# A change to a kernel

A Trainium2 kernel in raw Bass. Each change is traced through the code before it is run; then its result is given, and at the end why.

## The inputs

The reference program's inputs, by name, type and shape:

~~~text
x: float32 [128, 32, 512]
cond_512: float32 [128, 64]
L0_cond_weights: float32 [4, 32, 32, 3]
L0_cond_biases: float32 [4, 32]
L0_cond_mod_w: float32 [4, 32, 64]
L0_cond_mod_b: float32 [4, 32]
L0_ffn_w_gate_up: float32 [2752, 512]
L0_ffn_w_down: float32 [512, 1376]
L1_cond_weights: float32 [4, 32, 32, 3]
L1_cond_biases: float32 [4, 32]
L1_cond_mod_w: float32 [4, 32, 64]
L1_cond_mod_b: float32 [4, 32]
L1_ffn_up: float32 [16, 32, 128]
L1_ffn_down: float32 [16, 128, 32]
L1_ffn_perm: int32 [512]
~~~

## The kernel

This version passes the check below. Parts that the changes do not touch are left out, as marked.

~~~python
from contextlib import ExitStack
import numpy as np
import concourse.bass as bass
from concourse import mybir
F32 = mybir.dt.float32
F32R = mybir.dt.float32r
I32 = mybir.dt.int32
ALU = mybir.AluOpType
ACT = mybir.ActivationFunctionType
BATCH, CH, LEN = 128, 32, 512
P = 128
J = 4
NBLK = LEN // J
STYLE = 64
KT = 3
LAYERS = 4
# ... lines 17 to 19 left out
TB = 16
TOK = TB * CH
TURNS = BATCH // TB
GB = 4
GROUPS = BATCH // GB
SUBS = TB // GB
HB = TB // 2
HN = HB * CH
INNER = NBLK - 2
TQ, TL, TU = 5, 7, 9
# ... lines 30 to 33 left out
HEADS, HM = 16, 128
HPQ = P // CH
SEG = 3
NX, N1, NY, NZ, NV, NVB = 12, 10, 17, 14, 12, 9
# ... lines 38 to 49 left out
class Sems:
    def __init__(self, ctx, nc, L):
        def sem(name):
            return ctx.enter_context(nc.semaphore(f"{name}_{L}"))
        self.style_in = sem("style_in")
        self.lift_in = sem("lift_in")
        self.net_in = sem("net_in")
# ... lines 57 to 63 left out
        self.piece_hi = sem("piece_hi")
        self.piece_lo = sem("piece_lo")
# ... lines 66 to 69 left out
        self.out_done = [sem(f"out_done{s}") for s in range(SUBS)]
# ... lines 71 to 76 left out
        self.kept = sem("kept")
        self.first_ready = sem("first_ready")
# ... lines 79 to 81 left out
        if L == 0:
            self.res_end_in = sem("res_end_in")
            self.second_ready = sem("second_ready")
            self.mul_done = sem("mul_done")
            self.high_done = sem("high_done")
            self.hid_ready = sem("hid_ready")
# ... lines 88 to 93 stand in the diff
            self.t_high = sem("t_high")
            self.t_ready = sem("t_ready")
            self.sum_ready = sem("sum_ready")
            self.y_high = sem("y_high")
            self.y_ready = sem("y_ready")
OUT0 = 1
E_DMAS = J * J
STEPS = 6
# ... lines 102 to 104 left out
class NetSteps:
    def __init__(self, g0, groups, vec_before, net_before):
# ... lines 107 to 110 left out
        self.before = vec_before
        self.x = self.before + 3
        self.one = self.x + 2 * n1 + 2
        self.y = self.one + 4 * n1 + 2
# ... lines 115 to 125 left out
def build(nc, d, out):
# ... lines 127 to 132 left out
    MM = nc.tensor.matmul
    V = nc.vector
    with ExitStack() as top:
        def sb(name, shape, dt=F32, c=top):
            return c.enter_context(nc.sbuf_tensor(name, shape, dt))
        bank = [top.enter_context(nc.psum_tensor(f"bank{i}", [P, 512], F32)) for i in range(8)]
# ... lines 139 to 145 left out
        tg = sb("tg", [P, NTAB, GROUPS])
        bt = sb("bt", [P, 3, GROUPS])
        modb = sb("modb", [P, LAYERS])
        bias = sb("bias", [P, LAYERS])
        w2r = sb("w2r", [P, KT, CH])
# ... lines 151 to 162 stand in the diff
        rows = sb("rows", [2 * SEG, SUBS, 512], F32R)
        pick = sb("pick", [2 * SEG, P], F32R)
        with ExitStack() as place:
            sb("before_e", [P, (2 * J + 1) * TOK - 2 * SEG * P], F32, place)
            mid_e = sb("mid_e", [P, 2 * SEG * P], F32R, place)
        taps_e = sb("taps_e", [P, WINDOWS, TOK])
        xin = sb("xin", [P, TB, NBLK])
        a4 = sb("a4", [KT * CH, TOK])
        r0_h1b = sb("r0_h1b", [P, HN])
# ... lines 172 to 178 stand in the diff
        fb = middle[:, 0:2048]
        pick_raw = a4[0:2 * SEG, 0:P]
        def by_layer(v):
            return v.rearrange("p (l n) -> p l n", l=LAYERS)
        sj, dj, va = (by_layer(fa[:, n:n + 512]) for n in (0, 512, 1024))
# ... lines 184 to 186 left out
        wio = fb[0:CH, 640:1024].rearrange("p (l k o) -> p l k o", l=LAYERS, k=KT)
        wsq = fb[0:CH, 1024:1536].rearrange("p (l r o) -> p l r o", l=LAYERS, r=J)
        tab2 = by_layer(fb[:, 1536:2048])
        class Link:
# ... lines 191 to 196 left out
            def at(self, step):
                assert self.done == step, (self.done, step)
        def load_styles(sp, L):
            S = sems[L]
            for dst, src in ((cond, d["cond"]), (modw, d["modw"][L]), (wio, d["wio"][L]),
                             (modb[:], d["modb"][L])):
                sp.dma_start(dst, src).then_inc(S.style_in, 16)
# ... lines 204 to 211 stand in the diff
            q.dma_start(a4[:], a4_dram[L].rearrange("b o -> (b o)")[bass.ds(t * TOK, TOK)]
                        .partition_broadcast(KT * CH)).then_inc(sems[L].a4_in, 16)
        def spread(sp, L, hh):
            for g in range(J):
                tiles = 3 if g == 0 else 2
                for j in range(J):
                    sp.dma_start(taps_e[CH * j:CH * (j + 1), g + j:g + j + J * (tiles - 1) + 1:J,
                                        hh * HN:(hh + 1) * HN],
                                 h3[CH * g:CH * (g + 1), 0:tiles, :]).then_inc(sems[L].e_in[hh], 16)
        def style_products(pe, L, b):
            pe.wait_ge(sems[L].style_in, 16 * N_STYLE)
            for l in range(LAYERS):
                last = MM(b[:, l * BATCH:(l + 1) * BATCH], modw[:, l, :], cond, start=True, stop=True)
            last.then_inc(sems[L].prods, 1)
        def style_sums(pe, L, b):
            pe.wait_ge(sems[L].vec, STEP_SQ)
            for l in range(LAYERS):
                last = MM(b[:, l * BATCH:(l + 1) * BATCH], wsq[:, l, :, :].rearrange("p r o -> p (r o)"),
                          sq[:, l, :], start=True, stop=True)
            last.then_inc(sems[L].prods, 1)
        def style_flip(pe, L, b):
            pe.wait_ge(sems[L].vec, STEP_TAB)
            pe.wait_ge(sems[L].lift_in, 16 * N_LIFT)
            nc.tensor.transpose(b[:, 0:CH], tab2[0:CH, 0, :], ident[0:CH, 0:CH]).then_inc(sems[L].prods, 1)
# ... lines 236 to 269 left out
        def style_factors_3(dve, L, link, b):
# ... lines 271 to 275 left out
            for lift, which, p0, m in ((lift2a[:], 0, 0, P), (lift2b, 1, 3 * CH, CH)):
                t = h1a[p0:p0 + m, 0:TL * CH].rearrange("p (a b) -> p a b", a=TL)
                for k in range(KT):
                    w = w2r[p0:p0 + m, k, :].unsqueeze(1).to_broadcast([m, TL, CH])
                    f = coef[p0:p0 + m, which, k, :].unsqueeze(2).to_broadcast([m, TL, CH])
# ... lines 281 to 286 left out
        def style_factors_4(dve, L, link):
            for r in range(GB):
                q = slice(CH * r, CH * (r + 1))
                link(V.tensor_copy(tg[q, 0:D3, :], tab[q, :, r::GB]))
                link(V.tensor_copy(tg[q, D3:NTAB, :], tab2[q, :, r::GB]))
            for n, f in enumerate((D1, S2, S3)):
                link(V.tensor_scalar(bt[:, n, :], tg[:, f, :], bias[:, n:n + 1], None, ALU.mult))
        def step(pe, L, t, n, banks):
            S = sems[L]
            a, b = banks
            hh, st = divmod(n, 3)
            if n > 0:
                pe.wait_ge(S.kept, STEPS * t + n)
            if st == 0:
                pe.wait_ge(S.seed, 4 * t + 2 * (hh + 1))
                MM(a[:, 0:HN], lift1[:, 0:P], r0, start=True, stop=True)
# ... lines 303 to 316 stand in the diff
            f = tab[0:KT * CH, A3, bass.ds(t * TB + hh * HB, HB)].unsqueeze(2).to_broadcast([KT * CH, HB, CH])
            w = w4[:].unsqueeze(1).to_broadcast([KT * CH, HB, CH])
            V.tensor_tensor(r0.rearrange("p (b o) -> p b o", b=HB), w, f, ALU.mult).then_inc(S.seed, 1)
            dve.wait_ge(S.a4_in, 16 * t + 16)
            dve.wait_ge(S.seed, 4 * t + 2 * hh + 1)
            V.tensor_tensor(r0, r0, a4[:, hh * HN:(hh + 1) * HN], ALU.mult).then_inc(S.seed, 1)
        def keep(dve, L, t, n, banks):
            S = sems[L]
            a, b = banks
            hh, st = divmod(n, 3)
            dve.wait_ge(S.lifted, STEPS * t + n + 1)
# ... lines 328 to 334 stand in the diff
                last = V.tensor_tensor(dst.rearrange("p (b o) -> p b o", b=HB),
                                       src[0:m, at:at + HN].rearrange("p (b o) -> p b o", b=HB), f, ALU.mult)
            last.then_inc(S.kept, 1)
            if n == 0:
                first_matrix(dve, L, t, 1)
        def net_tiles(steps, one, two, ta, bd, e, banks, net_in):
            G = steps.groups
            wide = G * SEG
            def view(t, n):
                return t[:, 0:wide * n].rearrange("p (g s n) -> p g s n", g=G, s=SEG)
            return {"nx": view(one, NX), "n1": view(two, N1), "ny": view(one, NY), "nz": view(two, NZ),
                    "nv": view(one, NV), "nvb": view(two, NVB), "ta": ta, "view": view,
                    "no": ta[:, 0:SEG * G * J].rearrange("p (s j g) -> p s g j", s=SEG, j=J),
                    "bd": bd.rearrange("p (l n) -> p l n", n=P),
                    "e": e.rearrange("p (r s n) -> p r s n", r=2, s=SEG),
                    "steps": steps, "banks": banks, "net_in": net_in}
        def net_products(pe, L, T, stage):
            S = sems[L]
            bd, at = T["bd"], T["steps"]
            G = at.groups
            banks = T["banks"][stage]
            def taps(dst, l, ks, moving):
                for n, (k, src) in enumerate(zip(ks, moving)):
                    last = MM(dst, bd[:, l * KT + k, :], src, start=(n == 0), stop=(n == len(ks) - 1))
                last.then_inc(S.net, 1)
# ... lines 360 to 363 left out
            if stage == 1:
                pe.wait_ge(S.net_in, T["net_in"])
# ... lines 366 to 368 left out
            if stage == 2:
                pe.wait_ge(S.vec, at.one)
# ... lines 371 to 381 left out
            if stage == 5:
                pe.wait_ge(S.vec, at.o)
                for s in range(SEG):
                    last = nc.tensor.transpose(banks[0][0:G * J, s * P:(s + 1) * P],
                                               T["ta"][:, s * G * J:(s + 1) * G * J], ident[:])
                last.then_inc(S.net, 1)
        def net_values(dve, L, T, link, stage):
            S = sems[L]
            at = T["steps"]
            G = at.groups
            own = slice(at.g0, at.g0 + G)
# ... lines 393 to 409 left out
            if stage == 0:
                link.at(at.before)
                if L == 0:
                    dve.wait_ge(S.net_in, 32)
                else:
                    dve.wait_ge(sems[0].ends_kept, at.g0 + G)
# ... lines 416 to 462 left out
        def net_left(pe, L, T, stage):
            at = T["steps"]
            pe.wait_ge(sems[L].vec, (at.x, at.one, at.y, at.v, at.o, at.edge)[stage])
        def store_edges(sp, L, T, stored):
            at = T["steps"]
            sp.wait_ge(sems[L].vec, at.edge)
            G = at.groups
# ... lines 470 to 484 left out
        def load_res(sp, L, t, s, res):
            NR = res.shape[1]
            x_rows = x_of[L].rearrange("b c j n -> (b c) (j n)")
            sp.dma_start(res[:, s % NR, :], x_rows[bass.ds(t * TOK + s * P, P), :]).then_inc(sems[L].res_in[s % NR], 16)
        def store_out(sp, L, t, s, res):
# ... lines 490 to 492 left out
            sp.dma_start(y_rows[bass.ds(t * TOK + s * P, P), :], res[:, s % NR, :]).then_inc(sems[L].out_done[s % NR], 16)
        def reload_res(sp, L, t, s, res):
# ... lines 495 to 497 left out
            sp.wait_ge(sems[L].out_done[s % NR], 16 * (SUBS // NR * t + s // NR + 1))
            load_res(sp, L, *((t, s + NR) if s + NR < SUBS else (t + 1, s + NR - SUBS)), res)
        def sync_turn(sp, L, t, res, edges=None):
# ... lines 501 to 505 left out
            for hh in range(2):
                sp.wait_ge(S.kept, STEPS * t + STEPS + 3 * (hh + 1))
# ... lines 508 to 513 left out
        def convolve(pe, L, t, zero_rows=None):
# ... lines 515 to 518 left out
            for g in range(SUBS):
# ... lines 520 to 523 left out
                for bb in range(GB):
                    b = GB * g + bb
                    dst = bank[g][0:INNER, P * bb:P * (bb + 1)].rearrange("p (j o) -> p j o", j=J)
                    for s in (-1, 0, 1):
                        last = MM(dst, xin[:, b, 1 + s:1 + s + INNER],
                                  taps_e[:, J * (1 - s):J * (2 - s), CH * b:CH * (b + 1)],
                                  start=False, stop=(bb == GB - 1 and s == 1 and zero_rows is None))
                if zero_rows is None:
                    last.then_inc(S.conv_ready, 1)
            if zero_rows is not None:
                pe.wait_ge(S.rows_in, 16 * J * t + 16 * J)
                for g in range(SUBS):
                    MM(bank[g][:, :], pick[:], rows[:, g, :], start=False, stop=True).then_inc(S.conv_ready, 1)
        def three(dst, w_hi, w_lo, m_hi, m_lo, first, final):
            MM(dst, w_hi, m_hi, start=first, stop=False)
            MM(dst, w_hi, m_lo, start=False, stop=False)
            return MM(dst, w_lo, m_hi, start=False, stop=final)
        def z_view(z, g):
            return z[:, :, P * g:P * (g + 1)].rearrange("p j (b o) -> p b j o", b=GB)
        def z_bank(g):
            return bank[g][:, :].rearrange("p (b j o) -> p b j o", b=GB, j=J)
        def z_high_parts(act, L, t, z_hi):
            for g in range(SUBS):
                act.wait_ge(sems[L].conv_ready, SUBS * t + g + 1)
                nc.scalar.activation(z_view(z_hi, g), z_bank(g), ACT.Copy).then_inc(sems[L].z_high, 1)
        def z_low_parts(dve, L, t, z_hi, z_lo):
            for g in range(SUBS):
                dve.wait_ge(sems[L].z_high, SUBS * t + g + 1)
                V.tensor_tensor(z_view(z_lo, g), z_bank(g), z_view(z_hi, g).bitcast(F32),
                                ALU.subtract).then_inc(sems[L].z_ready, 1)
        def add_residual(dve, L, t, res, banks, end=None):
# ... lines 555 to 559 left out
                    dve.wait_ge(S.res_end_in, 16)
                    V.tensor_tensor(end[:, s % 2, :], banks[s][:, :], end[:, s % 2, :], ALU.add).then_inc(S.out_ready, 1)
                    continue
                dve.wait_ge(S.res_in[s % NR], 16 * (SUBS // NR * t + s // NR + 1))
                V.tensor_tensor(res[:, s % NR, :], banks[s][:, :], res[:, s % NR, :], ALU.add).then_inc(S.out_ready, 1)
# ... lines 565 to 583 stand in the diff
            dn_lo = sb("dn_lo", [P, NF, LEN], F32R, ctx)
            hid = sb("hid", [P, 2, TOK], F32, ctx)
            res = sb("res0", [P, 2, TOK], F32, ctx)
            with ExitStack() as pre:
                wide = GROUPS * SEG
                two, ta, bd = (sb(f"net_{n}_0", [P, w], F32, pre)[:] for n, w in
                               (("two", wide * NZ), ("ta", wide * NZ), ("bd", LAYERS * KT * P)))
                e = sb("net_e_0", [P, 2 * SEG * P], F32R, pre)[:]
                T = net_tiles(NetSteps(0, GROUPS, STEP_STYLED, 0), before_rows[:], two, ta, bd, e,
                              {1: bank[0:2], 2: (bank[2], bank[3], bank[6], bank[7]), 3: bank[0:4],
                               4: bank[6:7], 5: bank[7:8]}, 32)
            with ExitStack() as place:
                res_end = sb("res_end", [P, 2, TOK], F32, place)
            z_hi = sb("z_hi_0", [P, J, TOK], F32R, ctx)
            z_lo = sb("z_lo_0", [P, J, TOK], F32R, ctx)
            hid_hi = sb("hid_hi", [P, 2, TOK], F32R, ctx)
            hid_lo = sb("hid_lo", [P, 2, TOK], F32R, ctx)
# ... lines 601 to 607 left out
            def pair(c):
                return bank[2 * (c % 2)], bank[2 * (c % 2) + 1]
            BRIDGE = {1: {1: ("style", 0)}, 2: {1: ("style", 1)}, 3: {1: ("style", 2)}, 4: {1: ("net", 1)},
                      5: {0: ("net", 2)}, 6: {0: ("step", 0), 1: ("step", 1)}, 7: {0: ("net", 3)},
# ... lines 612 to 622 left out
            with nc.Block() as block:
                @block.sync
                def _(sp):
# ... lines 626 to 628 left out
                    sp.dma_start(xe1[:], d["xe0"]).then_inc(S.net_in, 16)
                    sp.dma_start(T["bd"], d["bd"][0]).then_inc(S.net_in, 16)
# ... lines 631 to 638 left out
                    for hh in range(2):
                        sp.wait_ge(S.kept, 3 * (hh + 1))
# ... lines 641 to 643 left out
                    sp.wait_ge(S.piece_lo, len(pieces))
# ... lines 645 to 649 left out
                    sp.wait_ge(S.conv_ready, SUBS * TURNS)
                    load_styles(sp, 1)
                    load_lifts(sp, 1)
                    sp.dma_start(T1["bd"], d["bd"][1]).then_inc(N.net_in, 16)
                    sp.wait_ge(N.vec, STEP_A4)
                    sp.dma_start(a4_dram[1], a4t[:]).then_inc(N.a4_out, 16)
                    sp.wait_ge(N.a4_out, 16)
# ... lines 657 to 660 left out
                    sp.wait_ge(N.kept, 3)
                    spread(sp, 1, 0)
                    sp.wait_ge(S.second_ready, NF * TURNS)
# ... lines 664 to 666 left out
                    sp.wait_ge(N.kept, 6)
# ... lines 668 to 671 left out
                def _(pool):
                    for i, (src, hi, lo) in enumerate(pieces):
# ... lines 674 to 677 left out
                        pool.wait_ge(S.piece_hi, i + 1)
                        nc.gpsimd.tensor_tensor(lo, raw, hi.bitcast(F32), ALU.subtract).then_inc(S.piece_lo, 1)
                    def keep_ends(t, s, tile):
# ... lines 681 to 683 left out
                        for e, n0 in ((0, 0), (1, NBLK - 2)):
                            last = nc.gpsimd.tensor_copy(ends[:, 0, e, :].rearrange("p (n j) -> p n j", j=J),
                                                         tile[:, n0:n0 + 2, :])
                        last.then_inc(S.ends_kept, 1)
# ... lines 688 to 693 left out
                def _(pe):
                    def gate_up(t, c, between=None):
# ... lines 696 to 698 left out
                        for which, ready in ((0, S.first_ready), (1, S.second_ready)):
# ... lines 700 to 703 left out
                            for j in range(J):
                                last = three(dst, gu_hi[:, j, col:col + m], gu_lo[:, j, col:col + m],
                                             z_hi[:, j, :], z_lo[:, j, :], j == 0, j == J - 1)
                            last.then_inc(ready, 1)
                    def down(t, c):
                        i0, m = FCH[c]
                        pe.wait_ge(S.hid_ready, NF * t + c + 1)
                        for s in range(SUBS):
                            hi = hid_hi[0:m, c % 2, P * s:P * (s + 1)]
                            lo = hid_lo[0:m, c % 2, P * s:P * (s + 1)]
                            last = three(bank[4 + s][:, :], hi, lo, dn_hi[0:m, c, :], dn_lo[0:m, c, :],
                                         c == 0, c == NF - 1)
                            if c == NF - 1:
                                last.then_inc(S.acc_ready, 1)
                        if c < NF - 1:
                            last.then_inc(S.down_done, 1)
# ... lines 720 to 729 left out
                    def bridge_left(c):
                        for kind, n in BRIDGE.get(c, {}).values():
                            if kind == "style":
                                pe.wait_ge(N.vec, (STEP_SQ, STEP_SUMS, STEP_A4)[n])
                            if kind == "net":
                                net_left(pe, 1, T1, n)
                            if kind == "step":
                                pe.wait_ge(N.kept, n + 1)
                    def turn(t, more):
# ... lines 739 to 742 left out
                        for c in range(NF):
                            if more and 2 <= c <= STEPS:
                                pe.wait_ge(S.kept, STEPS * t + STEPS + c)
# ... lines 746 to 757 left out
                            if c == 1 and more:
                                pe.wait_ge(S.kept, STEPS * t + STEPS + 1)
# ... lines 760 to 770 left out
                    first = (bank[4], bank[5])
# ... lines 772 to 787 left out
                    pe.wait_ge(S.piece_lo, len(pieces))
# ... lines 789 to 792 left out
                def _(act):
# ... lines 794 to 799 left out
                    nc.scalar.activation(pick[:], pick_raw, ACT.Copy).then_inc(pick_ready, 1)
                    style_root(act, 0)
                    for i, (src, hi, lo) in enumerate(pieces):
                        act.wait_ge(S.piece_in[i % 4], 16 * (i // 4 + 1))
                        nc.scalar.activation(hi, places[i % 4][0:hi.shape[0], 0:hi.shape[1]],
                                             ACT.Copy).then_inc(S.piece_hi, 1)
                        if i >= 1 and i + 3 < len(pieces):
                            act.wait_ge(S.piece_lo, i)
                            load_piece(i + 3)
                    act.wait_ge(zeroed, 1)
                    nc.scalar.activation(zero_rows, taps_e[CH:CH + 2 * SEG, 0, :], ACT.Copy).then_inc(zeros_ready, 1)
                    def turn(t, more):
                        if more:
# ... lines 813 to 815 left out
                        for c in range(NF):
                            m = FCH[c][1]
                            act.wait_ge(S.first_ready, NF * t + c + 1)
                            if c >= 2:
                                act.wait_ge(S.hid_ready, NF * t + c - 1)
                            nc.scalar.activation(hid[0:m, c % 2, :], pair(c)[0][0:m, :], ACT.Silu).then_inc(S.act_done, 1)
                            if not more and c == 2:
                                style_root(act, 1)
                    with act.Fori(0, TURNS - 1) as t:
                        turn(t, True)
                    turn(TURNS - 1, False)
                    act.wait_ge(S.second_ready, NF * TURNS)
                    for dst, src in ((prow_i[:], d["perm_row"].partition_broadcast(P)), (pcol_i[:], d["perm_col"]),
# ... lines 829 to 834 stand in the diff
                    link = Link(dve, S.vec)
                    style_factors_1(dve, 0, link, bank[0])
                    style_factors_2(dve, 0, link, bank[1])
                    style_factors_3(dve, 0, link, bank[2])
                    first = (bank[4], bank[5])
# ... lines 840 to 842 left out
                    keep(dve, 0, 0, 0, first)
                    net_values(dve, 0, T, link, 0)
                    keep(dve, 0, 0, 1, first)
                    net_values(dve, 0, T, link, 1)
                    keep(dve, 0, 0, 2, first)
                    keep(dve, 0, 0, 3, first)
                    keep(dve, 0, 0, 4, first)
                    net_values(dve, 0, T, link, 2)
                    keep(dve, 0, 0, 5, first)
                    for n in range(3, 6):
                        net_values(dve, 0, T, link, n)
                    next_link = Link(dve, N.vec)
                    def bridge(c, place):
                        kind, n = BRIDGE.get(c, {}).get(place, (None, 0))
                        if kind == "style":
                            (style_factors_1, style_factors_2, style_factors_3)[n](
                                dve, 1, next_link, pair(c + 1)[0])
# ... lines 860 to 868 left out
                    def hidden(t, c, m):
# ... lines 870 to 874 left out
                        V.tensor_tensor(hid_lo[0:m, k, :], hid[0:m, k, :], hid_hi[0:m, k, :].bitcast(F32),
                                        ALU.subtract).then_inc(S.hid_ready, 1)
                    def turn(t, more):
                        if more:
                            first_matrix(dve, 0, t + 1, 0)
                        z_low_parts(dve, 0, t, z_hi, z_lo)
                        if more:
                            keep(dve, 0, t + 1, 0, (bank[4], bank[5]))
                        for c in range(NF):
                            m = FCH[c][1]
                            if not more:
# ... lines 886 to 888 left out
                            V.tensor_tensor(hid[0:m, c % 2, :], hid[0:m, c % 2, :], pair(c)[1][0:m, :],
# ... lines 890 to 892 left out
                            other = pair(c + 1)
                            if more and 1 <= c < STEPS:
                                keep(dve, 0, t + 1, c, other)
                            if not more:
                                bridge(c, 1)
                        add_residual(dve, 0, t, res, bank[4:8], None if more else res_end)
                    with dve.Fori(0, TURNS - 1) as t:
                        turn(t, True)
                    turn(TURNS - 1, False)
        with ExitStack() as ctx:
            B, S = sems
# ... lines 904 to 925 stand in the diff
                def _(sp):
                    for s in range(2):
                        sp.wait_ge(B.out_done[s], 16 * (2 * TURNS))
                    for s in range(SUBS):
                        load_res(sp, 1, 0, s, res)
                    sync_turn(sp, 1, 0, res, T2)
                    with sp.Fori(1, TURNS - 1) as t:
                        sync_turn(sp, 1, t, res)
                    for s in range(SUBS):
                        store_out(sp, 1, TURNS - 1, s, res)
                    for s in range(SUBS):
                        sp.wait_ge(S.out_done[s], 16 * TURNS)
                @block.gpsimd
                def _(pool):
                    G = nc.gpsimd
# ... lines 941 to 949 stand in the diff
                        G.tensor_scalar(scatter[:, j, :], posrow[:], pcol[:, j:j + 1], None, ALU.is_equal).then_inc(S.onehot, 1)
                @block.tensor
# ... lines 952 to 958 stand in the diff
                            MM(dst, w, z_hi[:, j, :], start=(j == 0), stop=False)
# ... lines 960 to 975 stand in the diff
                            pe.wait_ge(S.y_ready, J * t + q - 1)
                        for r in range(HPQ):
                            h = HPQ * q + r
                            last = MM(bank[4 + q % 2][CH * r:CH * (r + 1), :], hd[:, h, :], hid[:, h % NH, :],
                                      start=True, stop=True)
                        last.then_inc(S.sum_ready, 1)
                    def turn(t, more, first=False):
                        pe.wait_ge(S.out_ready, SUBS * t + OUT0)
                        if more:
                            step(pe, 1, t + 1, 0, cbanks)
                        pe.wait_ge(S.z_ready, SUBS * t + SUBS)
                        if first:
                            pe.wait_ge(S.gathers, 1 + J)
# ... lines 989 to 994 stand in the diff
                            if h < HEADS:
# ... lines 996 to 1008 stand in the diff
                        if more:
                            pe.wait_ge(S.kept, STEPS * t + 2 * STEPS)
                        if first:
                            net_left(pe, 1, T2, 5)
                            pe.wait_ge(S.onehot, 1 + J)
                        for qs in (range(J - 1), range(J - 1, J)):
                            for s in range(SUBS):
                                for q in qs:
                                    if s == 0:
                                        pe.wait_ge(S.y_ready, J * t + q + 1)
                                    MM(obanks[s][:, :], y_hi[:, q, P * s:P * (s + 1)], scatter[:, q, :],
                                       start=(q == 0), stop=False)
                                    last = MM(obanks[s][:, :], y_lo[:, q, P * s:P * (s + 1)], scatter[:, q, :],
                                              start=False, stop=(q == J - 1))
                                if q == J - 1:
                                    last.then_inc(S.acc_ready, 1)
                        if more:
# ... lines 1026 to 1028 left out
                    with pe.Fori(1, TURNS - 1) as t:
                        turn(t, True)
                    turn(TURNS - 1, False)
                def t_tail(t, q, act=None, dve=None):
                    if act is not None:
# ... lines 1034 to 1059 stand in the diff
                            load_a4(act, 1, t + 1)
                        z_high_parts(act, 1, t, z_hi)
                        for q in range(2):
                            t_tail(t, q, act=act)
                        for h in range(HEADS + 2):
                            if h < HEADS:
                                act.wait_ge(S.first_ready, HEADS * t + h + 1)
                                if h >= NH:
                                    act.wait_ge(S.sum_ready, J * t + h // HPQ - 1)
                                nc.scalar.activation(hid[:, h % NH, :], bank[2 + h % 2][:, :], ACT.Gelu).then_inc(S.act_done, 1)
                            if h % 4 == 2 and 2 + h // 4 < J:
                                t_tail(t, 2 + h // 4, act=act)
                            if h >= 5 and h % 4 == 1:
                                q = (h - 5) // 4
                                act.wait_ge(S.sum_ready, J * t + q + 1)
                                nc.scalar.activation(y_hi[:, q, :], bank[4 + q % 2][:, :], ACT.Copy).then_inc(S.y_high, 1)
                    with act.Fori(0, TURNS - 1) as t:
                        turn(t, True)
                    turn(TURNS - 1, False)
                @block.vector
                def _(dve):
                    link = Link(dve, S.vec)
                    link.done = T1["steps"].edge
                    dve.engine_nop().then_inc(S.out_ready, OUT0)
                    dve.wait_ge(S.piece_in[1], 16 * 4)
                    V.tensor_copy(prow[:], prow_i[:]).then_inc(S.gathers, 1)
                    dve.wait_ge(S.gathers, 1)
                    for j in range(J):
                        V.tensor_scalar(gather[:, j, :], prow[:], poscol[:, j:j + 1], None, ALU.is_equal).then_inc(S.gathers, 1)
                    def turn(t, more, first=False):
# ... lines 1090 to 1104 stand in the diff
                                t_tail(t, 2 + h // 4, dve=dve)
                            if h >= 5 and h % 4 == 1:
                                q = (h - 5) // 4
                                dve.wait_ge(S.y_high, J * t + q + 1)
                                V.tensor_tensor(y_lo[:, q, :], bank[4 + q % 2][:, :], y_hi[:, q, :].bitcast(F32),
                                                ALU.subtract).then_inc(S.y_ready, 1)
                        add_residual(dve, 1, t, res, obanks)
                    turn(0, True, True)
                    with dve.Fori(1, TURNS - 1) as t:
                        turn(t, True)
                    turn(TURNS - 1, False)
def layouts(x, cond_512, w, perm, L1_ffn_up, L1_ffn_down, L0_ffn_w_gate_up, L0_ffn_w_down):
    f = np.float32
    a = {}
    a["x0"] = x.reshape(BATCH, CH, NBLK, J).transpose(0, 1, 3, 2)
    ends = np.stack([x[:, :, 0:2 * J], x[:, :, LEN - 2 * J:]], 2)
    a["xe0"] = ends.reshape(GROUPS, GB * CH, 2, 2 * J).transpose(1, 0, 2, 3)
    a["cond"] = cond_512.T
    per = {k: [] for k in ("modw", "modb", "bias", "wio", "bd", "lift1", "w2r", "lift3a", "lift3b", "w4")}
    for weights, biases, mod_w, mod_b in w:
        per["modw"].append(np.tile(mod_w.transpose(2, 0, 1), (1, 1, J)))
        per["modb"].append(np.tile(mod_b.T, (J, 1)))
        per["bias"].append(np.tile(biases.T, (GB, 1)))
        per["wio"].append(weights.transpose(2, 0, 3, 1))
        bd = np.zeros((P, LAYERS * KT, P), f)
        for l in range(LAYERS):
            for k in range(KT):
                m = weights[l, :, :, k] if l == 1 else weights[l, :, :, k].T
                for g in range(GB):
                    bd[g * CH:(g + 1) * CH, l * KT + k, g * CH:(g + 1) * CH] = m
        per["bd"].append(bd)
        lift1 = np.zeros((KT, CH, TQ, CH), f)
        for k4 in range(KT):
            for k3 in range(KT):
                lift1[k4, :, k4 + k3, :] = weights[2, :, :, k3]
        per["lift1"].append(lift1.reshape(KT * CH, TQ * CH))
        per["w2r"].append(np.tile(weights[1].transpose(1, 2, 0), (J, 1, 1)))
        lift3 = np.zeros((TL, CH, TU, CH), f)
        for la in range(TL):
            for u in range(TU):
# ... lines 1145 to 1153 stand in the diff
    c = compose_coefficients()
    coef = np.zeros((P, 2, KT, TL), f)
    coef[:, 0] = np.repeat(c[:4], CH, 0)
    coef[3 * CH:, 1] = c[4]
    a["coef"] = coef
    pick = np.zeros((2, SEG, P), f)
    pick[:, 0, P - 2] = 1
    pick[:, 1, P - 1] = 1
    pick[:, 2, :INNER] = 1
    a["pick"] = pick.reshape(2 * SEG, P)
    a["ident"] = np.eye(P, dtype=f)
    block_of = np.array(list(range(1, NBLK - 1)) + [0, NBLK - 1])
    pos = block_of[:, None] * J + np.arange(J)[None]
# ... lines 1167 to 1176 stand in the diff
    a["pos_row"] = natural.astype(f).reshape(1, LEN)
    a["pos_col"] = pos.astype(f)
    return a, natural
def kernel(x, cond_512, L0_cond_weights, L0_cond_biases, L0_cond_mod_w, L0_cond_mod_b, L0_ffn_w_gate_up,
           L0_ffn_w_down, L1_cond_weights, L1_cond_biases, L1_cond_mod_w, L1_cond_mod_b, L1_ffn_up,
# ... lines 1182 to 1186 left out
    w = [tuple(np.asarray(v) for v in layer) for layer in w]
    arrays, natural = layouts(np.asarray(x), np.asarray(cond_512), w, np.asarray(L1_ffn_perm),
                              np.asarray(L1_ffn_up), np.asarray(L1_ffn_down),
                              np.asarray(L0_ffn_w_gate_up), np.asarray(L0_ffn_w_down))
    nc = bacc.Bacc("TRN2", target_bir_lowering=False, num_devices=1, dynamic_dma_scratch_size=1024)
    ins, d = {}, {}
    for name, v in arrays.items():
        v = np.ascontiguousarray(v)
# ... lines 1195 to 1200 left out
    return np.ascontiguousarray(y.transpose(0, 1, 3, 2)).reshape(BATCH, CH, LEN)
~~~

## The check

Each version is built for the chip and then run in the instruction-level simulator with its race detector on. The run must end, and the outputs must be finite and agree with the reference within bounds. A version can fail by a data race, a semaphore race, a deadlock, NaN or inf, wrong values, a read of memory that it has not written, or a refusal by the build. The simulator fills memory that was never written with NaN and refuses most reads of bytes that still belong to an earlier tile.

## Change 1, to the kernel above

~~~diff
--- before.py
+++ after.py
@@ -88,6 +88,7 @@
             self.down_done = sem("down_done")
             self.ends_kept = sem("ends_kept")
         else:
+            self.up_high = sem("up_high")
             self.gathers = sem("gathers")
             self.onehot = sem("onehot")
             self.perm_ready = sem("perm_ready")
@@ -151,12 +152,12 @@
         coef = sb("coef", [P, 2, KT, TL])
         ident = sb("ident", [P, P])
         a4t = sb("a4t", [BATCH, CH])
-        lift1 = sb("lift1", [KT * CH, TQ * CH])
+        lift1_2b = sb("lift1_2b", [P, TL * CH])
+        lift1 = lift1_2b[0:KT * CH, 0:TQ * CH]
+        lift2b = lift1_2b[KT * CH:P, :].rearrange("p (a b) -> p a b", a=TL)
         lift2a = sb("lift2a", [P, TL, CH])
-        lift3a = sb("lift3a", [P, TU * CH])
-        lift_rest = sb("lift_rest", [P, TU * CH])
-        lift3b = lift_rest[0:3 * CH, :]
-        lift2b = lift_rest[3 * CH:P, 0:TL * CH].rearrange("p (a b) -> p a b", a=TL)
+        lift3a = sb("lift3a", [P, 5 * CH])
+        lift3b = sb("lift3b", [P, 8 * CH])
         w4 = sb("w4", [KT * CH, CH])
         with ExitStack() as place:
             before_rows = sb("before_rows", [P, SUBS * 512], F32, place)
@@ -172,7 +173,7 @@
         r0, h1b = r0_h1b[0:KT * CH, :], r0_h1b[KT * CH:P, :]
         h1a = sb("h1a", [P, HN])
         h2a = sb("h2a", [P, HN])
-        h2b = sb("h2b", [3 * CH, HN])
+        h2b = sb("h2b", [P, HN])
         h3 = sb("h3", [P, 3, HN])
         fa = xin[:].rearrange("p b n -> p (b n)")
         middle = taps_e[:, J - 1:2 * J + 1, :].rearrange("p w n -> p (w n)")
@@ -204,8 +205,8 @@
         def load_lifts(sp, L):
             S = sems[L]
             for dst, src in ((w2r[:], d["w2r"][L]), (coef[:], d["coef"]), (w4[:], d["w4"][L]),
-                             (bias[:], d["bias"][L]), (ident[:], d["ident"]), (lift1[:], d["lift1"][L]),
-                             (lift3a[:], d["lift3a"][L]), (lift3b, d["lift3b"][L])):
+                             (bias[:], d["bias"][L]), (ident[:], d["ident"]), (lift1, d["lift1"][L]),
+                             (lift3a[:], d["lift3a"][L]), (lift3b[:], d["lift3b"][L])):
                 sp.dma_start(dst, src).then_inc(S.lift_in, 16)
         N_STYLE, N_LIFT = 4, 8
         def load_a4(q, L, t):
@@ -303,14 +304,14 @@
                 last = MM(a[0:CH, HN:2 * HN], lift1[:, P:P + CH], r0, start=True, stop=True)
             if st == 1:
                 la, lb = (x.rearrange("p a b -> p (a b)") for x in (lift2a[:], lift2b))
-                for c0, m, at in ((0, P, 0), (P, 3 * CH, HN)):
-                    MM(a[0:m, at:at + HN], la[:, c0:c0 + m], h1a[:], start=True, stop=False)
-                    last = MM(a[0:m, at:at + HN], lb[:, c0:c0 + m], h1b, start=False, stop=True)
+                for c0, at in ((0, 0), (3 * CH, HN)):
+                    MM(a[:, at:at + HN], la[:, c0:c0 + P], h1a[:], start=True, stop=False)
+                    last = MM(a[:, at:at + HN], lb[:, c0:c0 + P], h1b, start=False, stop=True)
             if st == 2:
-                for c0, at in ((0, 0), (P, HN)):
-                    MM(a[:, at:at + HN], lift3a[:, c0:c0 + P], h2a[:], start=True, stop=False)
-                    MM(a[:, at:at + HN], lift3b[:, c0:c0 + P], h2b[:], start=False, stop=True)
-                last = MM(b[0:CH, 0:HN], lift3a[:, 2 * P:2 * P + CH], h2a[:], start=True, stop=True)
+                MM(a[:, 0:HN], lift3b[:, 0:P], h2b[:], start=True, stop=True)
+                MM(a[:, HN:2 * HN], lift3a[:, 0:P], h2a[:], start=True, stop=False)
+                MM(a[:, HN:2 * HN], lift3b[:, P:2 * P], h2b[:], start=False, stop=True)
+                last = MM(b[0:CH, 0:HN], lift3a[:, P:P + CH], h2a[:], start=True, stop=True)
             last.then_inc(S.lifted, 1)
         def first_matrix(dve, L, t, hh):
             S = sems[L]
@@ -328,7 +329,7 @@
             if st == 2 and not (isinstance(t, int) and t == 0 and hh == 0):
                 dve.wait_ge(S.e_in[1 - hh], 16 * E_DMAS * t + 16 * E_DMAS * hh)
             tiles = {0: ((h1a[:], a, 0, P), (h1b, a, HN, CH)),
-                     1: ((h2a[:], a, 0, P), (h2b[:], a, HN, 3 * CH)),
+                     1: ((h2a[:], a, 0, P), (h2b[:], a, HN, P)),
                      2: ((h3[:, 0, :], a, 0, P), (h3[:, 1, :], a, HN, P), (h3[0:CH, 2, :], b, 0, CH))}[st]
             for dst, src, at, m in tiles:
                 f = tab[0:m, (A2, A1, A0)[st], bass.ds(t * TB + hh * HB, HB)].unsqueeze(2).to_broadcast([m, HB, CH])
@@ -565,19 +566,20 @@
         with ExitStack() as ctx:
             S, N = sems
             with ExitStack() as second:
-                up_hi = sb("up_hi", [P, HEADS, HM], F32R, second)
-                up_lo = sb("up_lo", [P, HEADS, HM], F32R, second)
+                up = sb("up", [3 * CH, HEADS, HM], F32R, second)
+                up_part = sb("up_part", [3 * CH, HEADS, HM], F32R, second)
+                stage = sb("stage", [3 * CH, HEADS, HM], F32, second)
                 hd = sb("hd", [HM, HEADS, CH], F32, second)
                 gather = sb("gather", [P, J, LEN], F32R, second)
                 scatter = sb("scatter", [P, J, LEN], F32R, second)
-                stage = sb("stage", [P, HEADS, HM], F32, second)
                 prow_i = sb("prow_i", [P, LEN], I32, second)
+                prow = sb("prow", [P, LEN], F32, second)
+                posrow = sb("posrow", [P, LEN], F32, second)
+                bd_1 = sb("bd_1", [P, LAYERS * KT * P], F32, second)
                 pcol_i = sb("pcol_i", [P, J], I32, second)
-                prow = sb("prow", [P, LEN], F32, second)
                 pcol = sb("pcol", [P, J], F32, second)
-                posrow = sb("posrow", [P, LEN], F32, second)
                 poscol = sb("poscol", [P, J], F32, second)
-                second_bytes = 4 * (3 * HEADS * HM + HEADS * CH + 2 * J * LEN + 3 * LEN) + 3 * 64
+                second_bytes = 4 * (3 * HEADS * HM + HEADS * CH + 2 * J * LEN + 3 * LEN + LAYERS * KT * P) + 3 * 64
             gu_hi = sb("gu_hi", [P, J, 2 * FF], F32R, ctx)
             gu_lo = sb("gu_lo", [P, J, 2 * FF], F32R, ctx)
             dn_hi = sb("dn_hi", [P, NF, LEN], F32R, ctx)
@@ -829,6 +831,7 @@
                                      (posrow[:], d["pos_row"].partition_broadcast(P)), (poscol[:], d["pos_col"])):
                         act.dma_start(dst, src).then_inc(N.piece_in[1], 16)
                     act.dma_start(stage[:], d["up"]).then_inc(N.piece_in[0], 16)
+                    act.dma_start(bd_1[:], d["bd"][1]).then_inc(N.net_in, 16)
                     act.dma_start(hd[:], d["hd"]).then_inc(N.piece_in[2], 16)
                 @block.vector
                 def _(dve):
@@ -904,22 +907,23 @@
             sb("second_tiles", [P, second_bytes // 4], F32, ctx)
             res = sb("res1", [P, SUBS, TOK], F32, ctx)
             wide = (GROUPS // 2) * SEG
-            one, two, ta, bd = (sb(f"net_{n}_1", [P, w], F32, ctx)[:] for n, w in
-                                (("one", wide * NY), ("two", wide * NZ), ("ta", wide * NZ), ("bd", LAYERS * KT * P)))
+            one, two, ta = (sb(f"net_{n}_1", [P, w], F32, ctx)[:] for n, w in
+                            (("one", wide * NY), ("two", wide * NZ), ("ta", wide * NZ)))
             e = sb("net_e_1", [GROUPS // 2 * J, 2 * SEG * P], F32R, ctx)[:]
             z_hi = sb("z_hi_1", [P, J, TOK], F32R, ctx)
             z_lo = sb("z_lo_1", [P, J, TOK], F32R, ctx)
             NH = 2 * HPQ
             STEP_AT = {1: 1, 3: 2, 5: 3, 7: 4, 9: 5}
             hid = sb("hid1", [P, NH, TOK], F32, ctx)
-            tp = sb("tp", [P, 2, 2, TOK], F32R, ctx)
+            tp = sb("tp", [3 * CH, NH, TOK], F32R, ctx)
             y_hi = sb("y_hi", [P, J, TOK], F32R, ctx)
             y_lo = sb("y_lo", [P, J, TOK], F32R, ctx)
             cbanks = (bank[6], bank[7])
             T2 = net_tiles(NetSteps(GROUPS // 2, GROUPS // 2, T1["steps"].edge, T1["steps"].p_end),
-                           one, two, ta, bd, e, {1: cbanks[0:1], 2: cbanks, 3: cbanks, 4: cbanks[0:1],
-                                                 5: cbanks[1:2]}, 32)
-            NET_AT = {10: 1, 11: 2, 13: 3, 15: 4, 16: 5}
+                           one, two, ta, bd_1[:], e, {1: cbanks[1:2], 2: cbanks, 3: cbanks, 4: cbanks[1:2],
+                                                 5: cbanks[0:1]}, 32)
+            NET_AT = {0: 1, 2: 2, 7: 3, 11: 4, 14: 5}
+            STEP_AT_FIRST = {1: 1, 3: 2, 5: 3, 8: 4, 10: 5}
             obanks = (bank[0], bank[1], bank[6], bank[7])
             with nc.Block() as block:
                 @block.sync
@@ -941,9 +945,11 @@
                     for i in range(4):
                         h = slice(4 * i, 4 * i + 4)
                         pool.wait_ge(S.piece_hi, i + 1)
-                        G.tensor_tensor(up_lo[:, h, :], stage[:, h, :], up_hi[:, h, :].bitcast(F32),
+                        low = slice(2 * CH, 3 * CH)
+                        G.tensor_tensor(up[low, h, :], stage[low, h, :], up_part[low, h, :].bitcast(F32),
                                         ALU.subtract).then_inc(S.piece_lo, 1)
                     pool.wait_ge(S.piece_in[1], 16 * 4)
+                    pool.wait_ge(S.piece_lo, 4)
                     G.tensor_copy(pcol[:], pcol_i[:]).then_inc(S.onehot, 1)
                     pool.wait_ge(S.onehot, 1)
                     for j in range(J):
@@ -952,7 +958,7 @@
                 def _(pe):
                     def permute(t, q):
                         if q >= 2:
-                            pe.wait_ge(S.t_ready, J * t + q - 1)
+                            pe.wait_ge(S.t_ready, HEADS * t + HPQ * (q - 1))
                         dst = bank[q % 2][:, :]
                         for j in range(J):
                             w = gather[:, j, P * q:P * (q + 1)]
@@ -960,16 +966,11 @@
                             last = MM(dst, w, z_lo[:, j, :], start=False, stop=(j == J - 1))
                         last.then_inc(S.perm_ready, 1)
                     def head_up(t, h):
-                        q = h // HPQ
-                        if h % HPQ == 0:
-                            pe.wait_ge(S.t_ready, J * t + q + 1)
+                        pe.wait_ge(S.t_ready, HEADS * t + h + 1)
                         if h >= 2:
                             pe.wait_ge(S.act_done, HEADS * t + h - 1)
-                        pair = h % HPQ // 2
-                        own = slice(64 * pair, 64 * pair + 64)
-                        MM(bank[2 + h % 2][:, :], up_hi[:, h, :], tp[:, q % 2, pair, :], start=True, stop=False)
-                        MM(bank[2 + h % 2][:, :], up_lo[own, h, :], tp[own, q % 2, pair, :],
-                           start=False, stop=True).then_inc(S.first_ready, 1)
+                        MM(bank[2 + h % 2][:, :], up[:, h, :], tp[:, h % NH, :],
+                           start=True, stop=True).then_inc(S.first_ready, 1)
                     def heads_down(t, q):
                         pe.wait_ge(S.act_done, HEADS * t + HPQ * (q + 1))
                         if q >= 2:
@@ -989,6 +990,7 @@
                         permute(t, 0)
                         permute(t, 1)
                         if first:
+                            pe.wait_ge(S.up_high, 4)
                             pe.wait_ge(S.piece_lo, 4)
                             pe.wait_ge(S.piece_in[2], 16)
                         for h in range(HEADS + 2):
@@ -996,13 +998,13 @@
                                 head_up(t, h)
                             if h % 4 == 2 and 2 + h // 4 < J:
                                 permute(t, 2 + h // 4)
-                            if more and h in STEP_AT:
-                                step(pe, 1, t + 1, STEP_AT[h], cbanks)
+                            steps = STEP_AT_FIRST if first else STEP_AT
+                            if first and (h in NET_AT or h in steps):
+                                pe.wait_ge(S.kept, STEPS + 1 + sum(a < h for a in steps))
+                                net_left(pe, 1, T2, sum(a < h for a in NET_AT))
+                            if more and h in steps:
+                                step(pe, 1, t + 1, steps[h], cbanks)
                             if first and h in NET_AT:
-                                if NET_AT[h] == 1:
-                                    pe.wait_ge(S.kept, 2 * STEPS)
-                                else:
-                                    net_left(pe, 1, T2, NET_AT[h] - 1)
                                 net_products(pe, 1, T2, NET_AT[h])
                             if h >= 5 and h % 4 == 1:
                                 heads_down(t, (h - 5) // 4)
@@ -1034,26 +1036,25 @@
                         act.wait_ge(S.perm_ready, J * t + q + 1)
                         if q >= 2:
                             act.wait_ge(S.first_ready, HEADS * t + HPQ * (q - 1))
-                        for pair in range(2):
-                            own = slice(64 * pair, 64 * pair + 64)
-                            nc.scalar.activation(tp[own, q % 2, pair, :], bank[q % 2][own, :], ACT.Copy).then_inc(S.t_high, 1)
+                        for r in range(HPQ):
+                            nc.scalar.activation(tp[0:CH, (HPQ * q + r) % NH, :], bank[q % 2][CH * r:CH * (r + 1), :],
+                                                 ACT.Copy).then_inc(S.t_high, 1)
                     else:
-                        for pair in range(2):
-                            own = slice(64 * pair, 64 * pair + 64)
-                            rest = slice(64 - 64 * pair, P - 64 * pair)
-                            dve.wait_ge(S.t_high, 2 * J * t + 2 * q + pair + 1)
-                            last = V.tensor_tensor(tp[rest, q % 2, pair, :], bank[q % 2][own, :],
-                                                   tp[own, q % 2, pair, :].bitcast(F32), ALU.subtract)
-                        last.then_inc(S.t_ready, 1)
+                        for r in range(HPQ):
+                            h = HPQ * q + r
+                            dve.wait_ge(S.t_high, HEADS * t + h + 1)
+                            V.tensor_tensor(tp[CH:2 * CH, h % NH, :], bank[q % 2][CH * r:CH * (r + 1), :],
+                                            tp[0:CH, h % NH, :].bitcast(F32), ALU.subtract)
+                            V.tensor_copy(tp[2 * CH:3 * CH, h % NH, :], tp[0:CH, h % NH, :].bitcast(F32)
+                                          ).then_inc(S.t_ready, 1)
                 @block.scalar
                 def _(act):
-                    for s in range(2):
-                        act.wait_ge(B.out_done[s], 16 * (2 * TURNS))
-                    act.dma_start(T2["bd"], d["bd"][1]).then_inc(S.net_in, 16)
                     act.wait_ge(S.piece_in[0], 16)
                     for i in range(4):
                         h = slice(4 * i, 4 * i + 4)
-                        nc.scalar.activation(up_hi[:, h, :], stage[:, h, :], ACT.Copy).then_inc(S.piece_hi, 1)
+                        nc.scalar.activation(up_part[2 * CH:3 * CH, h, :], stage[2 * CH:3 * CH, h, :],
+                                             ACT.Copy).then_inc(S.piece_hi, 1)
+                        nc.scalar.activation(up[0:2 * CH, h, :], stage[0:2 * CH, h, :], ACT.Copy).then_inc(S.up_high, 1)
                     def turn(t, more):
                         if more:
                             act.wait_ge(S.seed, 4 * t + 4)
@@ -1090,15 +1091,16 @@
                         if more:
                             first_matrix(dve, 1, t + 1, 0)
                         z_low_parts(dve, 1, t, z_hi, z_lo)
+                        if first:
+                            net_values(dve, 1, T2, link, 0)
                         if more:
                             keep(dve, 1, t + 1, 0, cbanks)
                         for q in range(2):
                             t_tail(t, q, dve=dve)
                         for h in range(HEADS + 2):
-                            if more and h in STEP_AT:
-                                keep(dve, 1, t + 1, STEP_AT[h], cbanks)
-                            if first and h == 4:
-                                net_values(dve, 1, T2, link, 0)
+                            steps = STEP_AT_FIRST if first else STEP_AT
+                            if more and h in steps:
+                                keep(dve, 1, t + 1, steps[h], cbanks)
                             if first and h in NET_AT:
                                 net_values(dve, 1, T2, link, NET_AT[h])
                             if h % 4 == 2 and 2 + h // 4 < J:
@@ -1145,9 +1147,10 @@
                 k1 = (4 - u) - (la - 3) + 1
                 if 0 <= k1 < KT:
                     lift3[la, :, u, :] = weights[0, :, :, k1]
-        lift3 = lift3.reshape(TL * CH, TU * CH)
-        per["lift3a"].append(lift3[:P])
-        per["lift3b"].append(lift3[P:])
+        per["lift3a"].append(lift3[:4, :, 4:].reshape(P, 5 * CH))
+        lift3b = lift3[3:, :, :8].copy()
+        lift3b[0, :, 4:] = 0
+        per["lift3b"].append(lift3b.reshape(P, 8 * CH))
         per["w4"].append(weights[3].transpose(2, 1, 0).reshape(KT * CH, CH))
     for k, v in per.items():
         a[k] = np.stack(v)
@@ -1167,10 +1170,7 @@
     a["gu"] = L0_ffn_w_gate_up.T[pos].transpose(1, 0, 2)
     natural = (np.arange(NBLK)[None] * J + np.arange(J)[:, None]).reshape(-1)
     a["dn"] = L0_ffn_w_down.T[:, natural]
-    up = np.zeros((HPQ, CH, HEADS, HM), f)
-    for h in range(HEADS):
-        up[h % 2::2, :, h] = L1_ffn_up[h]
-    a["up"] = up.reshape(P, HEADS, HM)
+    a["up"] = np.tile(L1_ffn_up.transpose(1, 0, 2), (3, 1, 1))
     a["hd"] = L1_ffn_down.transpose(1, 0, 2)
     a["perm_row"] = perm.reshape(1, LEN)
     a["perm_col"] = perm.reshape(J, P).T
~~~

### Trace

1. Diff, in order.
 - `up_high`: new layer-1 semaphore.
 - `lift1_2b` [128,224] holds `lift1` (rows 0:96) and `lift2b` (rows 96:128). `lift3a` becomes 5·32 columns, `lift3b` [128,256].
 - `h2b` grows to 128 rows; `load_lifts` follows the names.
 - `step` st 1 and 2: new column ranges of the lift matrices. `keep` st 1: m = P.
 - Second tiles: `up`, `up_part`, `stage` on 96 rows; `bd_1` added; `second_bytes` grows by 6144.
 - Layer-0 scalar queue loads `bd_1`, incrementing `N.net_in`.
 - Layer 1: `bd` dropped, `tp` becomes [96,8,512], T2 banks and `NET_AT` change, `STEP_AT_FIRST` added.
 - Pool builds the low rows of `up` and gains a wait on `piece_lo`.
 - PE: `permute` and `head_up` count `t_ready` per head; one matmul per head; new first-turn waits.
 - `t_tail` works per head. The scalar prologue loses its `B.out_done` waits and its bd load.
 - Vector moves `net_values` 0 ahead of `keep` 0.
 - `layouts`: new `lift3a`, `lift3b`, `up`.

2. Do the lift matrices still give the same h3? k1 = 8−u−la, so u=0..3 needs la 3..6, u=4 needs la 2..4, u=5..7 needs la 0..3, and u=8 needs la 0. `la[:, c0:c0 + P]` with c0 = 96 makes h2b la 3..6 (96+128 = 224, in range). `lift3b[:, 0:P]` covers u 0..3. For u 4..7, `lift3a` has la 0..3 and `lift3b[0, :, 4:] = 0` stops la=3 counting twice. u=8 is `lift3a[:, P:P + CH]`. Values hold. `lift2b` sits on partitions 96:128, as does `h1b`, so the operands match. DMA fills rows 0:96 and `style_factors_3` fills the rest.

3. Is the head product right? `up` rows 0:64 are high parts and rows 64:96 are `stage − up_part`. `tp` rows are t_hi, t_lo, t_hi. The K=96 sum is u_hi·t_hi + u_hi·t_lo + u_lo·t_hi, the intended three terms. Scalar and Pool each write separate rows of `up`; PE waits `up_high` 4 and `piece_lo` 4 before the first head.

4. Are the new operands legal? `V.tensor_tensor(tp[CH:2 * CH...], bank[q % 2][CH * r:...], tp[0:CH...])` has one PSUM and one SBUF input. The Trainium skill's VectorE page restricts two SBUF inputs starting in different quadrants, which this is not. Pool's two inputs both start at partition 64, with no PSUM. In PSUM, scalar copies quadrant r+1 while vector, behind `t_high` 16t+h+1, reads at most quadrant r; the PSUM page says different quadrants of one bank do not collide.

5. Slots of `tp`: head 8 reuses slot 0. Scalar waits `first_ready` 16t+4(q−1); at q=2 that is 16t+4, heads 0..3 consumed. At q=0 of the next turn scalar has already waited for all 16 heads. `permute(2)` waits `t_ready` 16t+4, all of q=0. Sixteen increments per turn match.

6. First-turn order on banks 6 and 7. h=0: kept 7, vec x, net 1 in bank 7. h=1: kept 7, vec one, step 1. h=2: kept 8, net 2. h=3: kept 8, vec y, step 2. h=5: kept 9, step 3. h=7: kept 10, net 3. h=8: vec v, step 4. h=10: kept 11, step 5. h=11: kept 12, net 4. h=14: vec o, net 5. Vector issues net 0, keep 0, tails 0 and 1, net 1 at h=0, keep 1 at h=1, and so on in the same order. At h=2 vector does net 2 before tail 2, while PE issues `permute(2)` and then net 2 without needing that tail. No cycle.

7. Can `net_in` be met by mixed increments? The layer-0 sync queue adds 16 for T1; scalar adds the `bd_1` 16 only after `act.wait_ge(S.second_ready, NF * TURNS)`. PE passed T1 net 1 at bridge c=4, before its last `second_ready`. T2 waits 32, both loads. T1's own figure is left out. `bd_1` lies over the `gu` tiles, already consumed by then.

8. What went with the removed waits `act.wait_ge(B.out_done[s], 16 * (2 * TURNS))`? Those told the scalar engine that layer 0's last output stores had finished reading `res0` and `res_end`. Through `z_high`, vector inherited that order, and through vector so did PE. Only the sync queue still waits. The DMA page of the Trainium skill states that a completion semaphore is the order available; issue, or the end of the issuing queue's code, is not completion.

9. Does a layer-1 tile lie over `res0`? Both contexts start at the same stack address. Layer 1 in bytes: second 0–55488, res1 –63680, one –66944, two –69632, ta –72320, e –75392, z_hi –83584, z_lo –91776, hid1 –108160, tp –124544, y_hi –132736, y_lo –140928. Layer 0: `gu_hi` and `gu_lo` take 64·FF, `dn_hi` and `dn_lo` 4096·NF, hid 4096, then `res0` 4096. FF and NF are left out.
 - FF=1024, NF=8: `res0` at 102400–106496, under hid1 slots 5..7.
 - FF=1280, NF=10: 126976–131072, under y_hi.
 - FF=1365, NF=11: 136512–140608, under y_lo; q=1 ends at 136832. The old y_lo ended at 132736, clear of it.
 From about 1376 upward q=1 would clear it.

10. Does another chain order those writes after the stores? Sync, after its `out_done` waits, issues residual loads and `sync_turn`. The first thing vector takes from that is `keep` n=5, which waits `e_in[0]` ≥ 256+256 = 512. In turn 0 that keep now stands at h=10 (`10: 5`). Hid1 slots 5..7 are written at heads 5..7, and y_hi and y_lo of q=1 at h=9, all earlier. `keep` n=2 waits `e_in[1]` ≥ 256, from layer 0's spread, which precedes the `out_done` waits. z, t, y and act semaphores never pass through sync. `res_in` is waited for only in `add_residual`. No printed line orders the DMA reads of `res0` before these writes.

11. Space: layer 1 grows by 8192 less 640; layer 0 shrinks by 640. The total cannot be formed from the printed lines, but layer 0 is the larger context if FF is near 1365.

12. Weighing: the arithmetic, counts, banks and partitions close. The open fault is the dropped wait on layer 0's final stores, with layer-1 tiles over `res0` written before any wait that implies `out_done`. Which tile collides depends on unseen FF; most plausible sizes collide. The forecast is a reported race between the store's read of `res0` and a layer-1 write, with a pass possible if the sizes clear or the block's end drains DMAs.

Verdict before the run: it fails with a data race (chance of passing: 27 in 100).

### Result

The version passed the check.

## Why change 1 passed

A near version failed with a data race:

~~~text
RaceCondition: Serialization hazard (Pool instruction with Q7 core 0 reading SBUF partitions 64-79 then Pool instruction with Q7 core 4 reading SBUF partitions 64-79): the earlier instruction is Pool instruction #110 and engine Pool is only synchronized with Pool instructions through #106 when the current instruction issues; two Q7 cores both reading, or both writing, the same 16 SBUF partitions at the same time can corrupt data and hang the Pool engine (seen on trn2 hardware). Make the Pool engine wait for the earlier instruction's completion before it issues the current one.
Earlier instruction:
[cut]
~~~

From that version to this one:

~~~diff
--- before.py
+++ after.py
@@ -950,4 +950,5 @@
                                         ALU.subtract).then_inc(S.piece_lo, 1)
                     pool.wait_ge(S.piece_in[1], 16 * 4)
+                    pool.wait_ge(S.piece_lo, 4)
                     G.tensor_copy(pcol[:], pcol_i[:]).then_inc(S.onehot, 1)
                     pool.wait_ge(S.onehot, 1)
~~~

The Pool engine is where the near version broke. The change cuts its subtract to 32 partitions: `low = slice(2 * CH, 3 * CH)`, partitions 64 to 95. A Pool instruction's Q7 cores are counted from its operand's start partition, so there core 0 serves partitions 64-79. The next Pool compute instruction, `G.tensor_copy(pcol[:], pcol_i[:])`, starts at partition 0, so its core 4 serves the same 64-79.

The GPSIMD page of the Trainium skill says consecutive Pool instructions are no barrier between cores. `pool.wait_ge(S.piece_lo, 4)` is the order: each of the four subtracts adds one on completion, so 4 means all have finished. `pool.wait_ge(S.onehot, 1)` then covers the copy before `scatter` is built.

The near version differs only by that wait. Its message names core 0 then core 4 on 64-79, with Pool synchronized through #106 and the earlier instruction at #110: likely the last subtract, then the copy. The rule for two reads comes from the message; the skill page's own warning is of a stale read.

In the kernel before the change, `up_lo[:, h, :]` spanned all partitions from 0, so each core kept its own 16 and no wait was needed there.

On a chip. No chip run of this version is shown, and a pass in the simulator leaves that open.

The trace in hindsight. Steps 8 to 10 led to the wrong verdict. The removed `act.wait_ge(B.out_done[s], 16 * (2 * TURNS))` was called a lost order for `res0`, and the overlap that would make it matter came from guessed values of `FF` and `NF`. The run of the passing version reported no such race. The definitions of `FF` and `NF` are left out, but the printed input shapes give `FF` = 1376 and so `NF` = 11: `res0` then lies over y_lo of q=2 and q=3, which are written at h=13 and h=17, behind `keep` n=5 at h=10 and its wait for `e_in[0]` ≥ 512, which step 10 names. Step 12's "most plausible sizes collide" rested on the guessed sizes.

No step tested the added `pool.wait_ge(S.piece_lo, 4)`. Step 1 lists it, and step 4 stops at "Pool's two inputs both start at partition 64, with no PSUM". Operand legality was checked, but not the neighbour on the same engine. The new `low` slice beside `pcol[:]`, which starts at 0, shows the shift of cores, and the wait between them shows it closed. The counts in steps 5 and 6 recount correctly. Step 11's 640 does not: `lift1`, `lift3a` and `lift_rest` took 640 + 1152 + 1152 = 2944 bytes per partition, and `lift1_2b`, `lift3a` and `lift3b` take 896 + 640 + 1024 = 2560, so the shared tiles shrink by 384.

To carry over. When a Pool instruction's start partition changes, check that a completion wait separates it from neighbouring Pool instructions with another start partition that touch the same 16 partitions, reads included.
